# A change to a kernel

A Trainium2 kernel in Tile for eight cores. Each change is traced through the code before it is run; then its result is given, and at the end why.

## The inputs

From the reference program:

~~~python
kernel_name = 'mk_adj_preln_d2_adj_r2_3d5ef0'
~~~

The reference program's inputs, by name, type and shape, before any split over the cores:

~~~text
x: bfloat16 [3327, 256]
adj: bfloat16 [3327, 3327]
L0_gnn_W_sa: bfloat16 [256, 256]
L0_gnn_a_sa: bfloat16 [1, 512]
L0_gnn_W_gcnb: bfloat16 [256, 256]
L0_gnn_b_gcnb: bfloat16 [256]
L0_gnn_Wa: bfloat16 [1, 512]
L0_gnn_ba: bfloat16 [1]
L0_gnn_Wb: bfloat16 [1, 512]
L0_gnn_bb: bfloat16 [1]
L1_gnn_W_stack: bfloat16 [2, 256, 512]
~~~

## The kernel

This version passes the check below.

~~~python
import math
from contextlib import ExitStack
import concourse.bass as bass
import concourse.tile as tile
from concourse import mybir
BF = mybir.dt.bfloat16
F32 = mybir.dt.float32
ACTF = mybir.ActivationFunctionType
ALU = mybir.AluOpType
AX = mybir.AxisListType
R = 8
L = 416
NB = 26
GROUP = [list(range(8))]
CHUNKS = ((0, 256, 2, (0, 128)), (256, 160, 3, (256, 288)))
ROW0 = (0, 128, 256, 288)
def input_shard_spec():
    return {}
def split(lo, hi, n):
    return [(a, min(a + n, hi)) for a in range(lo, hi, n)]
def weave(main, side, every=1):
    for k, _ in enumerate(main):
        if k % every == every - 1:
            next(side, None)
def drain(gen):
    for _ in gen:
        pass
def kernel(tc: tile.TileContext, ins: dict, outs: list) -> None:
    nc = tc.nc
    x, adj = ins["x"], ins["adj"]
    out = outs[0]
    with ExitStack() as ctx:
        ctx.enter_context(
            tc.manual_schedule(
                engines={mybir.EngineType.PE, mybir.EngineType.Activation, mybir.EngineType.DVE, mybir.EngineType.Pool}
            )
        )
        const = ctx.enter_context(tc.tile_pool(name="const", bufs=1))
        work = ctx.enter_context(tc.tile_pool(name="work", bufs=2))
        big = ctx.enter_context(tc.tile_pool(name="big", bufs=1))
        rows = ctx.enter_context(tc.tile_pool(name="rows", bufs=2))
        psum = ctx.enter_context(tc.tile_pool(name="psum", bufs=2, space=bass.MemoryType.PSUM))
        def ps_s(dt=F32):
            return psum.tile([128, 512 if dt == F32 else 1024], dt, name="s", bufs=3)
        def ps_o():
            return psum.tile([128, 512], F32, name="o")
        def ps_m(dt=F32):
            return psum.tile([128, 512 if dt == F32 else 1024], dt, name="m")
        def ps_d():
            return psum.tile([128, 512], F32, name="d", bufs=1)
        pid = nc.sync.partition_id()
        off = nc.s_assert_within(
            nc.sync.snap(pid * L - ((pid + 1) >> 3)), 0, 2911, skip_runtime_bounds_check_because="partition_id is in range(8)"
        )
        xo = const.tile([128, 4, 256], BF, name="xo")
        nc.sync.dma_start(out=xo[:, 0:3, :], in_=x[bass.ds(off, 384), :].rearrange("(c p) d -> p c d", p=128))
        nc.sync.dma_start(out=xo[:, 3, :], in_=x[bass.ds(off + 288, 128), :])
        Wsa = const.tile([128, 2, 256], BF, name="Wsa")
        nc.scalar.dma_start(out=Wsa[:], in_=ins["L0_gnn_W_sa"].rearrange("(e p) k -> p e k", p=128))
        acol = const.tile([128, 2, 2], BF, name="acol")
        nc.scalar.dma_start(
            out=acol[:].rearrange("p t k -> p (t k)").unsqueeze(2), in_=ins["L0_gnn_a_sa"].rearrange("o (k p) -> p k o", p=128)
        )
        Araw = big.tile([128, 4, 3328], BF, name="Araw", tag="SA")
        Araw3 = Araw[0:32, 3, :]
        segs = ((0, 1664, 0), (1664, 2912, 1664), (2912, 3328, 2911))
        for lo, hi, src in segs:
            nc.sync.dma_start(
                out=Araw[:, 0:2, lo:hi], in_=adj[bass.ds(off, 256), src : src + hi - lo].rearrange("(c p) j -> p c j", p=128)
            )
        ident = const.tile([128, 128], BF, name="ident")
        nc.vector.memset(ident[:], 1.0)
        nc.gpsimd.affine_select(
            out=ident[:], in_=ident[:], compare_op=ALU.is_equal, fill=0.0, base=0, pattern=[[-1, 128]], channel_multiplier=1
        )
        mhalf = const.tile([128, 4], F32, name="mhalf")
        nc.vector.memset(mhalf[:], -0.5)
        lneps = const.tile([128, 1], F32, name="lneps")
        nc.vector.memset(lneps[:], math.log(1e-5))
        ones = const.tile([128, 128], BF, name="ones")
        nc.vector.memset(ones[:], 1.0)
        ones0 = const.tile([128, 1], BF, name="ones0")
        nc.vector.memset(ones0[:], 1.0)
        nc.vector.memset(ones0[0:1, :], 0.0)
        bgz = const.tile([128, 256], BF, name="bgz")
        nc.vector.memset(bgz[:], 0.0)
        def layernorm_relu(src, dst, cs):
            n = len(cs)
            st = work.tile([128, n, 6], F32, name="st")
            mv = work.tile([128, n, 2], F32, name="mv")
            for i, c in enumerate(cs):
                nc.vector.bn_stats(out=st[:, i, :], in_=src[:, c, :])
            for i, c in enumerate(cs):
                nc.vector.bn_aggr(out=mv[:, i, :], in_=st[:, i, :])
            ve = work.tile([128, n], F32, name="ve")
            nc.vector.tensor_scalar(out=ve[:].unsqueeze(2), in0=mv[:, :, 1:2], scalar1=1e-5, scalar2=None, op0=ALU.add)
            rs = work.tile([128, n], F32, name="rs")
            nc.gpsimd.tensor_tensor(out=rs[:], in0=ve[:], in1=mhalf[:, 0:n], op=ALU.pow)
            ctr = work.tile([128, n // 2, 256], F32, name="ctr")
            for i in range(1, n, 2):
                nc.vector.tensor_scalar(
                    out=ctr[:, i // 2, :], in0=src[:, cs[i], :], scalar1=mv[:, i, 0:1], scalar2=0.0, op0=ALU.subtract, op1=ALU.max
                )
            yield
            nb = work.tile([128, n], F32, name="nb")
            nc.vector.scalar_tensor_tensor(
                out=nb[:].unsqueeze(2), in0=mv[:, :, 0:1], scalar=-1.0, in1=rs[:].unsqueeze(2), op0=ALU.mult, op1=ALU.mult
            )
            for i, c in enumerate(cs):
                if i % 2 == 0:
                    nc.scalar.activation(out=dst[:, c, :], in_=src[:, c, :], func=ACTF.Relu, scale=rs[:, i : i + 1], bias=nb[:, i : i + 1])
                else:
                    nc.vector.tensor_scalar(out=dst[:, c, :], in0=ctr[:, i // 2, :], scalar1=rs[:, i : i + 1], scalar2=None, op0=ALU.mult)
        def rows_to_T(rowt, dst, ch):
            o, n, _, starts = CHUNKS[ch]
            pt = ps_m(BF)
            for e in range(2):
                for i, s0 in enumerate(starts):
                    nc.tensor.transpose(
                        pt[:, n * e + s0 - o : n * e + s0 - o + 128], rowt[:, 2 * ch + i, 128 * e : 128 * e + 128], ident[:]
                    )
            nc.vector.tensor_copy(out=dst, in_=pt[:, 0 : 2 * n].rearrange("p (e f) -> p e f", e=2))
        def exchange(pieces):
            names = list(dict.fromkeys(name for name, _, _ in pieces))
            with tc.collective(replica_groups=GROUP, shared_outs=[d for _, d, _ in pieces], sems=len(names)) as cc:
                sem = dict(zip(names, cc.sems))
                inc = dict.fromkeys(names, 0)
                for name, dst, src in pieces:
                    inc[name] += cc.remote_dma_broadcast_einops(dst, src, remote_sem=sem[name], repeat="R p f -> S p R f")
                for name in names:
                    cc.wait_inc(sem[name], inc[name], acquire=[d for k, d, _ in pieces if k == name])
        def row_pieces(rowt, ch):
            if ch == 0:
                t = rows.tile([128, R, 512], BF, name="yr0")
                return (t[:].rearrange("p r (c f) -> p r c f", c=2),), [("R0", t[:], rowt[:, 0:2, :].rearrange("p c f -> p (c f)"))]
            t = rows.tile([128, R, 256], BF, name="yr1")
            t3 = rows.tile([128, R, 256], BF, name="yr3", bufs=1)
            return (t[:], t3), [("R1", t[:], rowt[:, 2, :]), ("R1", t3[96:128, :, :], rowt[96:128, 3, :])]
        def row_rest(g):
            rem = rows.tile([128, 2, 256], BF, name="rem")
            for k in range(4):
                nc.gpsimd.tensor_copy(out=rem[32 * k : 32 * k + 32, :, :], in_=g[1][96:128, k::4, :])
            return g[0], rem
        def row_block(g0, g1, b, e):
            if b < 16:
                return g0[0][:, b // 2, b % 2, 128 * e : 128 * e + 128]
            if b < 24:
                return g1[0][:, b - 16, 128 * e : 128 * e + 128]
            return g1[1][:, b - 24, 128 * e : 128 * e + 128]
        Arem = big.tile([128, 3, 2, 128], BF, name="Arem")
        Arem3 = big.tile([32, 2, 128], BF, name="Arem3")
        AT = big.tile([128, NB, L], BF, name="AT")
        em = big.tile([128, NB, L], BF, name="em", tag="SB")
        def adj_cols(raw, rem, b):
            if b < 24:
                lo = L * (b // 2) + 128 * (b % 2) if b < 16 else L * (b - 16) + 256
                return raw[:, lo : lo + 128]
            return rem[:, b - 24, :]
        def transposed(pt, b0, b1, o, n, eng):
            ptv = pt[:, 0 : n * (b1 - b0)].rearrange("p (b f) -> p b f", f=n)
            eng(out=AT[:, b0:b1, o : o + n], in_=ptv)
        def remainder_cols(raw, rem):
            nc.gpsimd.tensor_copy(
                out=rem.rearrange("p k (r f) -> p (k r) f", f=32), in_=raw.rearrange("p (r f) -> p r f", f=L)[:, :, 384:416]
            )
        def transpose_adj0():
            order = [(0, 4), (4, 8), (16, 20), (8, 12), (12, 16), (20, 24), (24, 26)]
            for q, (b0, b1) in enumerate(order):
                pt = ps_s(BF)
                for b in range(b0, b1):
                    for c in range(2):
                        lo = 256 * (b - b0) + 128 * c
                        nc.tensor.transpose(pt[:, lo : lo + 128], adj_cols(Araw[:, c, :], Arem[:, c], b), ident[:])
                transposed(pt, b0, b1, 0, 256, nc.scalar.copy if q % 2 else nc.vector.tensor_copy)
                yield
        def transpose_adj1():
            for b0, b1 in split(0, NB, 8):
                pt = ps_s(BF)
                for b in range(b0, b1):
                    nc.tensor.transpose(pt[:, 128 * (b - b0) : 128 * (b - b0) + 128], adj_cols(Araw[:, 2, :], Arem[:, 2], b), ident[:])
                transposed(pt, b0, b1, 256, 128, nc.scalar.copy)
                yield
            pt = ps_s(BF)
            for b in range(NB):
                nc.tensor.transpose(pt[:, 32 * b : 32 * b + 32], adj_cols(Araw3, Arem3, b), ident[0:32, 0:32])
            transposed(pt, 0, NB, 384, 32, nc.scalar.copy)
            yield
        hrow = const.tile([128, 4, 256], BF, name="hrow")
        ln = layernorm_relu(xo, hrow, range(4))
        next(ln)
        WsT = const.tile([128, 2, 256], BF, name="WsT")
        pt = ps_m(BF)
        for k in range(2):
            for e in range(2):
                nc.tensor.transpose(pt[:, 256 * k + 128 * e : 256 * k + 128 * e + 128], Wsa[:, e, 128 * k : 128 * k + 128], ident[:])
        nc.vector.tensor_copy(out=WsT[:], in_=pt[:, 0:512].rearrange("p (k f) -> p k f", k=2))
        pv = ps_m()
        for e in range(2):
            for k in range(2):
                nc.tensor.matmul(
                    pv[:, 2 * e : 2 * e + 2], lhsT=WsT[:, k, 128 * e : 128 * e + 128], rhs=acol[:, :, k], start=k == 0, stop=k == 1
                )
        drain(ln)
        v2b = const.tile([128, 2, 2], BF, name="v2b")
        nc.vector.tensor_copy(out=v2b[:], in_=pv[:, 0:4].rearrange("p (e t) -> p e t", e=2))
        at0 = transpose_adj0()
        next(at0)
        hT = const.tile([128, 2, L], BF, name="hT")
        for ch, (o, n, _, _) in enumerate(CHUNKS):
            rows_to_T(hrow, hT[:, :, o : o + n], ch)
        psr = ps_m()
        for c in range(4):
            for e in range(2):
                nc.tensor.matmul(
                    psr[:, 2 * c : 2 * c + 2], lhsT=hT[:, e, ROW0[c] : ROW0[c] + 128], rhs=v2b[:, e, :], start=e == 0, stop=e == 1
                )
        slsr = const.tile([128, 4, 2], F32, name="slsr")
        nc.vector.tensor_copy(out=slsr[:], in_=psr[:, 0:8].rearrange("p (c t) -> p c t", t=2))
        sro = const.tile([128, 4], F32, name="sro")
        nc.vector.tensor_copy(out=sro[:].unsqueeze(2), in_=slsr[:, :, 1:2])
        srg = const.tile([128, R, 4], F32, name="srg")
        h0, p0 = row_pieces(hrow, 0)
        h1, p1 = row_pieces(hrow, 1)
        exchange([*p0, ("s", srg[:], sro[:]), *p1])
        nc.vector.tensor_copy(out=Araw[:, 2, 0:1], in_=hrow[:, 3, 0:1])
        nc.vector.tensor_copy(out=Araw3[:, 0:1], in_=hrow[0:32, 3, 0:1])
        for lo, hi, src in ((0, 2912, 0), segs[2]):
            nc.sync.dma_start(out=Araw[:, 2, lo:hi], in_=adj[bass.ds(off + 256, 128), src : src + hi - lo])
            nc.sync.dma_start(out=Araw3[:, lo:hi], in_=adj[bass.ds(off + 384, 32), src : src + hi - lo])
        Wg = const.tile([128, 2, 256], BF, name="Wg")
        nc.sync.dma_start(out=Wg[:], in_=ins["L0_gnn_W_gcnb"].rearrange("(e p) k -> p e k", p=128))
        wg = const.tile([128, 2, 2, 2], BF, name="wg")
        gb = const.tile([128, 2], BF, name="gb")
        for t, (wn, bn) in enumerate((("L0_gnn_Wa", "L0_gnn_ba"), ("L0_gnn_Wb", "L0_gnn_bb"))):
            nc.sync.dma_start(
                out=wg[:, :, :, t : t + 1].rearrange("p h e o -> p (h e) o"), in_=ins[wn].rearrange("o (k p) -> p k o", p=128)
            )
            nc.sync.dma_start(out=gb[:, t : t + 1], in_=ins[bn][:].unsqueeze(0).broadcast_to([128, 1]))
        nc.sync.dma_start(out=bgz[0:1, :], in_=ins["L0_gnn_b_gcnb"][:].unsqueeze(0))
        Wst = const.tile([128, 2, 2, 512], BF, name="Wst")
        nc.sync.dma_start(out=Wst[:], in_=ins["L1_gnn_W_stack"].rearrange("l (e p) k -> p l e k", p=128))
        vlB = const.tile([128, 2, 128], BF, name="vlB")
        nc.vector.tensor_copy(out=vlB[:], in_=v2b[:, :, 0:1].broadcast_to([128, 2, 128]))
        nc.vector.memset(Araw[:, 0:2, 2912:2913], 0.0)
        for c in range(2):
            remainder_cols(Araw[:, c, :], Arem[:, c])
        drain(at0)
        epsr = const.tile([128, 4], F32, name="epsr")
        nc.scalar.activation(out=epsr[:].unsqueeze(2), in_=slsr[:, :, 0:1], func=ACTF.Exp, scale=0.01, bias=lneps[:])
        psl = ps_m()
        for e in range(2):
            nc.tensor.matmul(psl[:, 0:L], lhsT=vlB[:, e, :], rhs=hT[:, e, :], start=e == 0, stop=e == 1)
        SL = const.tile([128, L], F32, name="SL")
        nc.scalar.activation(out=SL[:], in_=psl[:, 0:L], func=ACTF.Copy, scale=0.99)
        srall = const.tile([128, NB], F32, name="srall")
        nc.vector.tensor_copy(out=srall[:, 0:16].rearrange("p (r c) -> p r c", c=2), in_=srg[:, :, 0:2])
        nc.vector.tensor_copy(out=srall[:, 16:24], in_=srg[:, :, 2])
        for g in range(4):
            nc.vector.tensor_copy(out=srall[32 * g : 32 * g + 32, 24:26], in_=srg[96:128, g::4, 3])
        sr01 = const.tile([128, NB], F32, name="sr01")
        nc.vector.tensor_scalar(out=sr01[:], in0=srall[:], scalar1=0.01, scalar2=None, op0=ALU.mult)
        def edge_weights(ch):
            o, n, w, _ = CHUNKS[ch]
            late = None
            for b0, b1 in split(0, NB, w):
                k = b1 - b0
                v = work.tile([128, w, n], F32, name="v", tag="D", bufs=4)
                for b in range(b0, b1):
                    eng = nc.gpsimd if b % 3 == 2 else nc.vector
                    eng.tensor_scalar(
                        out=v[:, b - b0, :], in0=SL[:, o : o + n], scalar1=srall[:, b : b + 1], scalar2=sr01[:, b : b + 1],
                        op0=ALU.add, op1=ALU.max,
                    )
                ee = work.tile([128, w, n], BF, name="ee", tag="P", bufs=3)
                nc.scalar.activation(out=ee[:, 0:k, :], in_=v[:, 0:k, :], func=ACTF.Exp, scale=-1.0)
                mk = work.tile([128, w, n], BF, name="mk", tag="PA", bufs=3)
                nc.vector.tensor_scalar(out=mk[:, 0:k, :], in0=AT[:, b0:b1, o : o + n], scalar1=0.0, scalar2=None, op0=ALU.not_equal)
                if late is not None:
                    nc.vector.tensor_tensor(**late)
                late = dict(out=em[:, b0:b1, o : o + n], in0=ee[:, 0:k, :], in1=mk[:, 0:k, :], op=ALU.mult)
                yield
            nc.vector.tensor_tensor(**late)
        def weighted_sum(po, g0, g1, b, rhs, n, first, last):
            for e in range(2):
                nc.tensor.matmul(
                    po[:, n * e : n * e + n], lhsT=row_block(g0, g1, b, e), rhs=rhs,
                    start=first and e == 0, stop=last, skip_group_check=True,
                )
        def row_sums(pd, col, w, b, starts, o, first, last):
            for i, s0 in enumerate(starts):
                nc.tensor.matmul(
                    pd[:, col + i : col + i + 1], lhsT=w[:, s0 - o : s0 - o + 128], rhs=(ones0[:] if b == 14 else ones[:, 0:1]),
                    start=first and i == 0, stop=last, skip_group_check=True,
                )
        G = const.tile([128, 2, 2, 256], BF, name="G")
        def make_G(l):
            WT = work.tile([128, 4, 256], BF, name="WT", tag="t")
            for k0 in (0, 2):
                pt = ps_m(BF)
                for k in range(2):
                    for e in range(2):
                        nc.tensor.transpose(
                            pt[:, 256 * k + 128 * e : 256 * k + 128 * e + 128],
                            Wst[:, l, e, 128 * (k0 + k) : 128 * (k0 + k) + 128], ident[:],
                        )
                nc.scalar.copy(out=WT[:, k0 : k0 + 2, :], in_=pt[:, 0:512].rearrange("p (k f) -> p k f", k=2))
                yield
            pg = ps_m()
            for e in range(2):
                for kk in range(2):
                    nc.tensor.matmul(
                        pg[:, 256 * e : 256 * e + 256], lhsT=WT[:, kk, 128 * e : 128 * e + 128], rhs=WT[:, 2 + kk, :],
                        start=kk == 0, stop=kk == 1,
                    )
            nc.scalar.copy(out=G[:, l, :, :], in_=pg[:].rearrange("p (e f) -> p e f", e=2))
        x1 = const.tile([128, 4, 256], F32, name="x1")
        xh = const.tile([128, 4, 256], F32, name="xh")
        gbh = const.tile([128, 2], F32, name="gbh")
        yrow = const.tile([128, 4, 256], BF, name="yrow0")
        def publish(rowt, Tt, ch):
            n = CHUNKS[ch][1]
            rows_to_T(rowt, Tt[:], ch)
            ta = rows.tile([128, R, 2 * n], BF, name=f"yT{ch}", bufs=1)
            g, pieces = row_pieces(rowt, ch)
            exchange([(f"T{ch}", ta[:], Tt[:].rearrange("p e f -> p (e f)")), *pieces])
            return ta[:].rearrange("p r (e f) -> p r e f", e=2), g
        def T_rest(tv):
            remT = rows.tile([128, 2, 2, 128], BF, name="remT", bufs=1)
            for e in range(2):
                nc.gpsimd.tensor_copy(out=remT[:, e, :, :].rearrange("p k (r f) -> p (k r) f", f=32), in_=tv[:, :, e, 128:160])
            return remT
        def project(l, Tt, ch):
            n = CHUNKS[ch][1]
            QT = const.tile([128, 2, n], BF, name=f"QT{ch}")
            pq = ps_m()
            for e in range(2):
                for d in range(2):
                    nc.tensor.matmul(
                        pq[:, n * e : n * e + n], lhsT=G[:, l, d, 128 * e : 128 * e + 128], rhs=Tt[:, d, :], start=d == 0, stop=d == 1
                    )
            nc.scalar.copy(out=QT[:], in_=pq[:, 0 : 2 * n].rearrange("p (e f) -> p e f", e=2))
            return QT
        Tg, Rg, QTs = {}, {}, {}
        pD = ps_d()
        h1r = []
        def sum_neighbours(ch, store):
            o, n, _, _ = CHUNKS[ch]
            po = ps_o()
            for b in range(NB):
                if b == 16 and not h1r:
                    h1r.append(row_rest(h1))
                weighted_sum(po, h0, (h1r or [None])[0], b, AT[:, b, o : o + n], n, b == 0, b == NB - 1)
                if b % 2:
                    yield
            AhT = const.tile([128, 2, n], BF, name=f"AhT{ch}")
            nc.scalar.copy(out=AhT[:], in_=po[:, 0 : 2 * n].rearrange("p (e f) -> p e f", e=2))
            store.append(AhT)
        def sum_attention(ch, store):
            o, n, w, starts = CHUNKS[ch]
            po = ps_o()
            for b0, b1 in split(0, NB, w):
                for b in range(b0, b1):
                    weighted_sum(po, h0, h1r[0], b, em[:, b, o : o + n], n, b == 0, b == NB - 1)
                for b in range(b0, b1):
                    row_sums(pD, 2 * ch, em[:, b, o : o + n], b, starts, o, ch == 0 and b == 0, b == NB - 1)
                yield
            EhT = const.tile([128, 2, n], BF, name=f"EhT{ch}")
            nc.scalar.copy(out=EhT[:], in_=po[:, 0 : 2 * n].rearrange("p (e f) -> p e f", e=2))
            store.append(EhT)
        def gates(ch, AhT, store):
            o, n, w, starts = CHUNKS[ch]
            pg = ps_m()
            pb = ps_s()
            for i, s0 in enumerate(starts):
                s = slice(s0 - o, s0 - o + 128)
                for e in range(2):
                    nc.tensor.matmul(pg[:, 2 * i : 2 * i + 2], lhsT=hT[:, e, s0 : s0 + 128], rhs=wg[:, 1, e, :], start=e == 0, stop=False)
                for e in range(2):
                    nc.tensor.matmul(pg[:, 2 * i : 2 * i + 2], lhsT=AhT[:, e, s], rhs=wg[:, 0, e, :], start=False, stop=e == 1)
                for e in range(2):
                    nc.tensor.matmul(pb[:, 256 * i : 256 * i + 256], lhsT=AhT[:, e, s], rhs=Wg[:, e, :], start=e == 0, stop=False)
                nc.tensor.matmul(pb[:, 256 * i : 256 * i + 256], lhsT=ones[:], rhs=bgz[:], start=False, stop=True)
            yield
            g1 = work.tile([128, 2, 2], F32, name="g1")
            nc.vector.scalar_tensor_tensor(
                out=g1[:], in0=pg[:, 0:4].rearrange("p (c t) -> p c t", t=2), scalar=0.5,
                in1=gbh[:].unsqueeze(1).broadcast_to([128, 2, 2]), op0=ALU.mult, op1=ALU.add,
            )
            nc.scalar.activation(out=g1[:], in_=g1[:], func=ACTF.Tanh)
            yield
            g3 = work.tile([128, 2, 2], F32, name="g3")
            nc.vector.tensor_scalar(out=g3[:], in0=g1[:], scalar1=0.5, scalar2=0.5, op0=ALU.mult, op1=ALU.add)
            xb = work.tile([128, 2, 256], F32, name="xb", tag="t2")
            for i in range(2):
                nc.scalar.activation(out=xb[:, i, :], in_=pb[:, 256 * i : 256 * i + 256], func=ACTF.Copy, scale=g3[:, i, 1:2])
            store.extend((g3, xb))
        def conclude0(ch, EhT, g3, xb):
            o, n, w, starts = CHUNKS[ch]
            rd = work.tile([128, 2], F32, name="rd")
            nc.vector.tensor_tensor(out=rd[:], in0=pD[:, 2 * ch : 2 * ch + 2], in1=epsr[:, 2 * ch : 2 * ch + 2], op=ALU.add)
            nc.vector.reciprocal(out=rd[:], in_=rd[:])
            ga = work.tile([128, 2], F32, name="ga")
            nc.vector.tensor_tensor(out=ga[:].unsqueeze(2), in0=g3[:, :, 0:1], in1=rd[:].unsqueeze(2), op=ALU.mult)
            pa = ps_s()
            for i, s0 in enumerate(starts):
                for e in range(2):
                    nc.tensor.matmul(
                        pa[:, 256 * i : 256 * i + 256], lhsT=EhT[:, e, s0 - o : s0 - o + 128], rhs=Wsa[:, e, :], start=e == 0, stop=e == 1
                    )
            yield
            z = work.tile([128, 2, 256], F32, name="z", tag="t")
            for i in range(2):
                nc.vector.scalar_tensor_tensor(
                    out=z[:, i, :], in0=pa[:, 256 * i : 256 * i + 256], scalar=ga[:, i : i + 1], in1=xb[:, i, :], op0=ALU.mult, op1=ALU.add
                )
                nc.scalar.activation(out=z[:, i, :], in_=z[:, i, :], func=ACTF.Tanh, scale=0.5)
            yield
            for i in range(2):
                c = 2 * ch + i
                nc.vector.scalar_tensor_tensor(out=x1[:, c, :], in0=z[:, i, :], scalar=0.5, in1=xh[:, c, :], op0=ALU.mult, op1=ALU.add)
            ln = layernorm_relu(x1, yrow, (2 * ch, 2 * ch + 1))
            next(ln)
            yield
            drain(ln)
            yield
            Tt = const.tile([128, 2, n], BF, name=f"yTo{ch}", bufs=2)
            Tg[ch], Rg[ch] = publish(yrow, Tt, ch)
            yield
            QTs[ch] = project(0, Tt, ch)
        nc.vector.memset(Araw[:, 2:3, 2912:2913], 0.0)
        nc.vector.memset(Araw3[:, 2912:2913], 0.0)
        nc.vector.tensor_scalar(out=gbh[:], in0=gb[:], scalar1=0.5, scalar2=None, op0=ALU.mult)
        remainder_cols(Araw[:, 2, :], Arem[:, 2])
        remainder_cols(Araw3, Arem3[:])
        a0, a1, e0, e1, gx0, gx1 = [], [], [], [], [], []
        ew0 = edge_weights(0)
        ah0 = sum_neighbours(0, a0)
        for _ in range(8):
            next(ah0)
        for _ in range(6):
            next(ew0)
        drain(ah0)
        drain(transpose_adj1())
        mg = make_G(0)
        drain(mg)
        ga0 = gates(0, a0[0], gx0)
        weave(ew0, ga0, 2)
        drain(ga0)
        for c in range(4):
            nc.gpsimd.tensor_scalar(out=xh[:, c, :], in0=xo[:, c, :], scalar1=0.5, scalar2=None, op0=ALU.add)
        drain(sum_attention(0, e0))
        ew1 = edge_weights(1)
        ah1 = sum_neighbours(1, a1)
        c0 = conclude0(0, e0[0], *gx0)
        next(c0)
        for _ in range(2):
            next(ew1)
            next(ah1)
            next(ah1)
        next(c0)
        for _ in range(2):
            next(ew1)
            next(ah1)
            next(ah1)
        next(c0)
        next(ew1)
        for _ in range(2):
            next(ah1)
        next(c0)
        next(ew1)
        drain(ah1)
        ga1 = gates(1, a1[0], gx1)
        se1 = sum_attention(1, e1)
        next(ga1)
        next(se1)
        next(c0)
        next(ew1)
        next(se1)
        next(ga1)
        drain(c0)
        next(se1)
        drain(ew1)
        drain(ga1)
        drain(se1)
        c1 = conclude0(1, e1[0], *gx1)
        mg = make_G(1)
        next(c1)
        next(mg)
        next(c1)
        next(mg)
        next(c1)
        drain(mg)
        pending = c1
        PARTS = ((0, 16), (16, NB))
        def attention_layer(l, yin, pending):
            Ss = [
                big.tile([128, NB, CHUNKS[0][1]], F32, name="S0", tag="SA"),
                big.tile([128, NB, CHUNKS[1][1]], F32, name="S1", tag="SB"),
            ]
            runs, mx, al, po, carry, den, remT, Rr = {}, {}, {}, {}, {}, {}, [], []
            pd = ps_d()
            RR = {}
            def scores(ch, part):
                o, n, w, _ = CHUNKS[ch]
                S = Ss[ch]
                lo, hi = PARTS[part]
                half = (hi - lo) // 2
                run = work.tile([128, half, n], BF, name="run")
                done, late = 0, None
                for u0, u1 in split(lo, hi, w):
                    ps = ps_s()
                    for b in range(u0, u1):
                        for e in range(2):
                            if b < 16:
                                lhsT = Tg[0][:, b // 2, e, 128 * (b % 2) : 128 * (b % 2) + 128]
                            elif b < 24:
                                lhsT = Tg[1][:, b - 16, e, 0:128]
                            else:
                                lhsT = remT[0][:, e, b - 24, :]
                            nc.tensor.matmul(
                                ps[:, n * (b - u0) : n * (b - u0) + n], lhsT=lhsT, rhs=QTs[ch][:, e, :], start=e == 0, stop=e == 1
                            )
                    nc.scalar.copy(out=S[:, u0:u1, :], in_=ps[:, 0 : n * (u1 - u0)].rearrange("p (b f) -> p b f", f=n))
                    if late is not None:
                        nc.vector.tensor_tensor(**late)
                        late = None
                    ready = max(0, u1 - lo - half)
                    if ready - done >= 2 * w or (ready > done and u1 == hi):
                        late = dict(
                            out=run[:, done:ready, :], in0=S[:, lo + done : lo + ready, :],
                            in1=S[:, lo + half + done : lo + half + ready, :], op=ALU.max,
                        )
                        done = ready
                    yield
                nc.vector.tensor_tensor(**late)
                runs[ch, part] = run
            def row_max(ch, part):
                o, n, w, starts = CHUNKS[ch]
                run = runs[ch, part]
                k = run.shape[1]
                while k > 1:
                    h = k // 2
                    nc.vector.tensor_tensor(out=run[:, 0:h, :], in0=run[:, 0:h, :], in1=run[:, k - h : k, :], op=ALU.max)
                    k -= h
                yield
                pm = ps_m(BF)
                for i, s0 in enumerate(starts):
                    nc.tensor.transpose(pm[:, 128 * i : 128 * i + 128], run[:, 0, s0 - o : s0 - o + 128], ident[:])
                mcol = work.tile([128, 2], F32, name="mcol", bufs=4)
                nc.vector.tensor_reduce(out=mcol[:], in_=pm[:, 0:256].rearrange("p (c f) -> p c f", c=2), axis=AX.X, op=ALU.max)
                if part:
                    nc.vector.tensor_tensor(out=mcol[:], in0=mcol[:], in1=mx[ch, 0][0][:], op=ALU.max)
                mB = work.tile([128, 2, 128], BF, name="mB")
                nc.vector.tensor_copy(out=mB[:], in_=mcol[:].unsqueeze(2).broadcast_to([128, 2, 128]))
                yield
                pM = ps_m()
                for i, s0 in enumerate(starts):
                    nc.tensor.matmul(pM[:, s0 - o : s0 - o + 128], lhsT=mB[:, i, :], rhs=ident[:], start=True, stop=True)
                M = work.tile([128, n], F32, name=f"M{ch}")
                nc.scalar.copy(out=M[:], in_=pM[:, 0:n])
                mx[ch, part] = mcol, M
                yield
                if part:
                    a = work.tile([128, n], F32, name="al")
                    nc.vector.tensor_tensor(out=a[:], in0=mx[ch, 0][1][:], in1=M[:], op=ALU.subtract)
                    nc.scalar.activation(out=a[:], in_=a[:], func=ACTF.Exp)
                    ac = work.tile([128, 2], F32, name="ac")
                    nc.vector.tensor_tensor(out=ac[:], in0=mx[ch, 0][0][:], in1=mcol[:], op=ALU.subtract)
                    nc.scalar.activation(out=ac[:], in_=ac[:], func=ACTF.Exp)
                    al[ch] = a, ac
            def rescale(ch):
                o, n, w, starts = CHUNKS[ch]
                a, ac = al[ch]
                cy = work.tile([128, 2, n], BF, name="carry")
                nc.vector.tensor_tensor(
                    out=cy[:], in0=po[ch, 0][:, 0 : 2 * n].rearrange("p (e f) -> p e f", e=2),
                    in1=a[:].unsqueeze(1).broadcast_to([128, 2, n]), op=ALU.mult,
                )
                dn = work.tile([128, 2], F32, name="den")
                nc.vector.tensor_tensor(out=dn[:], in0=pd[:, 4 * ch : 4 * ch + 2], in1=ac[:], op=ALU.mult)
                carry[ch], den[ch] = cy, dn
            groups = [
                (ch, part, b0, b1) for ch in range(2) for part in range(2) for b0, b1 in split(*PARTS[part], 2 * CHUNKS[ch][2])
            ]
            def attend():
                Ds, Ps, PAs = {}, {}, {}
                for t in range(len(groups) + 2):
                    if t < len(groups):
                        ch, part, b0, b1 = groups[t]
                        o, n, w, _ = CHUNKS[ch]
                        k = b1 - b0
                        D = work.tile([128, 2 * w, n], BF, name="D", tag="D", bufs=4)
                        eng = nc.gpsimd if t % 2 else nc.vector
                        eng.tensor_tensor(
                            out=D[:, 0:k, :], in0=Ss[ch][:, b0:b1, :],
                            in1=mx[ch, part][1][:].unsqueeze(1).broadcast_to([128, k, n]), op=ALU.subtract,
                        )
                        P = work.tile([128, 2 * w, n], BF, name="P", tag="P", bufs=3)
                        nc.scalar.activation(out=P[:, 0:k, :], in_=D[:, 0:k, :], func=ACTF.Exp)
                        Ps[t] = P
                    if 0 <= t - 1 < len(groups):
                        ch, part, b0, b1 = groups[t - 1]
                        o, n, w, _ = CHUNKS[ch]
                        k = b1 - b0
                        PA = work.tile([128, 2 * w, n], BF, name="PA", tag="PA", bufs=3)
                        nc.vector.tensor_tensor(out=PA[:, 0:k, :], in0=Ps[t - 1][:, 0:k, :], in1=AT[:, b0:b1, o : o + n], op=ALU.mult)
                        PAs[t - 1] = PA
                    if 0 <= t - 2 < len(groups):
                        ch, part, b0, b1 = groups[t - 2]
                        o, n, w, starts = CHUNKS[ch]
                        lo, hi = PARTS[part]
                        if b0 == lo:
                            po[ch, part] = ps_o()
                        for b in range(b0, b1):
                            row_sums(pd, 4 * ch + 2 * part, Ps[t - 2][:, b - b0, :], b, starts, o, t == 2 and b == 0, b == hi - 1)
                        if part and not Rr:
                            Rr.append(row_rest(RR[1]))
                        for b in range(b0, b1):
                            weighted_sum(
                                po[ch, part], RR[0], (Rr or [None])[0], b, PAs[t - 2][:, b - b0, :], n, b == lo, not part and b == hi - 1
                            )
                        if part and b1 == hi:
                            for e in range(2):
                                nc.tensor.matmul(
                                    po[ch, 1][:, n * e : n * e + n], lhsT=ident[:], rhs=carry[ch][:, e, :],
                                    start=False, stop=True, skip_group_check=True,
                                )
                    yield
            yrn = const.tile([128, 4, 256], BF, name=f"yrow{l + 1}")
            def conclude(ch):
                o, n, w, starts = CHUNKS[ch]
                rd = work.tile([128, 2], F32, name="rd")
                nc.vector.tensor_tensor(out=rd[:], in0=pd[:, 4 * ch + 2 : 4 * ch + 4], in1=den[ch][:], op=ALU.add)
                nc.vector.reciprocal(out=rd[:], in_=rd[:])
                oT = const.tile([128, 2, n], BF, name=f"oT{ch}")
                nc.scalar.copy(out=oT[:], in_=po[ch, 1][:, 0 : 2 * n].rearrange("p (e f) -> p e f", e=2))
                yield
                pw = ps_m()
                for i, s0 in enumerate(starts):
                    for d in range(2):
                        nc.tensor.matmul(
                            pw[:, 256 * i : 256 * i + 256], lhsT=oT[:, d, s0 - o : s0 - o + 128], rhs=Wst[:, l, d, 0:256],
                            start=d == 0, stop=d == 1,
                        )
                t = work.tile([128, 2, 256], F32, name="t", tag="t")
                for i in range(2):
                    c = 2 * ch + i
                    nc.vector.scalar_tensor_tensor(
                        out=t[:, i, :], in0=pw[:, 256 * i : 256 * i + 256], scalar=rd[:, i : i + 1], in1=yin[:, c, :],
                        op0=ALU.mult, op1=ALU.add,
                    )
                for i in range(2):
                    c = 2 * ch + i
                    if l == 0:
                        nc.vector.scalar_tensor_tensor(
                            out=yrn[:, c, :], in0=t[:, i, :], scalar=0.01, in1=t[:, i, :], op0=ALU.mult, op1=ALU.max
                        )
                    else:
                        t2 = work.tile([128, 256], F32, name="t2", tag="t2")
                        nc.vector.scalar_tensor_tensor(out=t2[:], in0=t[:, i, :], scalar=0.01, in1=t[:, i, :], op0=ALU.mult, op1=ALU.max)
                        nc.vector.tensor_tensor(out=yrn[:, c, :], in0=t2[:], in1=x1[:, c, :], op=ALU.add)
                yield
                if l == 0:
                    Tt = const.tile([128, 2, n], BF, name=f"yTo{ch}", bufs=2)
                    Tg[ch], Rg[ch] = publish(yrn, Tt, ch)
                    yield
                    QTs[ch] = project(1, Tt, ch)
                    return
                g, pieces = row_pieces(yrn, ch)
                exchange(pieces)
                o7 = out[0 : 7 * L, :].rearrange("(r n) d -> r n d", n=L)
                o8 = out[7 * L - 1 : 8 * L - 1, :]
                if ch == 0:
                    for c in range(2):
                        nc.sync.dma_start(out=o7[:, 128 * c : 128 * c + 128, :].rearrange("r p d -> p r d"), in_=g[0][:, 0:7, c, :])
                    nc.sync.dma_start(out=o8[0:256, :].rearrange("(c p) d -> p c d", p=128), in_=g[0][:, 7, :, :])
                else:
                    nc.sync.dma_start(out=o7[:, 256:384, :].rearrange("r p d -> p r d"), in_=g[0][:, 0:7, :])
                    nc.scalar.dma_start(out=o7[:, 384:416, :].rearrange("r p d -> p r d"), in_=g[1][96:128, 0:7, :])
                    nc.scalar.dma_start(out=o8[256:384, :], in_=g[0][:, 7, :])
                    nc.sync.dma_start(out=o8[384:416, :], in_=g[1][96:128, 7, :])
            s00 = scores(0, 0)
            next(pending, None)
            next(s00)
            next(pending, None)
            drain(pending)
            RR.update(Rg)
            drain(s00)
            r00 = row_max(0, 0)
            next(r00)
            weave(scores(1, 0), r00, 2)
            drain(r00)
            r10 = row_max(1, 0)
            next(r10)
            remT.append(T_rest(Tg[1]))
            weave(scores(0, 1), r10, 2)
            drain(r10)
            at = attend()
            s11 = scores(1, 1)
            r01 = row_max(0, 1)
            next(at)
            next(r01)
            next(s11)
            next(at)
            next(r01)
            next(s11)
            next(at)
            next(r01)
            next(s11)
            next(at)
            drain(r01)
            drain(s11)
            r11 = row_max(1, 1)
            next(at)
            next(r11)
            next(at)
            rescale(0)
            next(r11)
            next(at)
            next(r11)
            next(at)
            drain(r11)
            next(at)
            c0 = conclude(0)
            next(c0)
            next(at)
            next(c0)
            next(at)
            next(at)
            rescale(1)
            next(c0, None)
            next(at)
            drain(c0)
            drain(at)
            pending = conclude(1)
            next(pending)
            next(pending)
            return yrn, pending
        y1, pending = attention_layer(0, yrow, pending)
        _, pending = attention_layer(1, y1, pending)
        drain(pending)
~~~

## The check

Each version is built for the chip and then run in the instruction-level simulator with its race detector on. The run must end, and the outputs must be finite and agree with the reference within bounds. A version can fail by a data race, a semaphore race, a deadlock, NaN or inf, wrong values, a read of memory that it has not written, or a refusal by the build. The simulator fills memory that was never written with NaN and refuses most reads of bytes that still belong to an earlier tile. Tile gives a tile its slot at its first write; tiles of one tag take their slots in the order in which the code first writes them, while other ready work may be reordered; a deadlock over slots is found when the kernel is built.

## Change 1, to the kernel above

~~~diff
--- before.py
+++ after.py
@@ -241,10 +241,10 @@
         nc.sync.dma_start(out=Wst[:], in_=ins["L1_gnn_W_stack"].rearrange("l (e p) k -> p l e k", p=128))
         vlB = const.tile([128, 2, 128], BF, name="vlB")
         nc.vector.tensor_copy(out=vlB[:], in_=v2b[:, :, 0:1].broadcast_to([128, 2, 128]))
-        nc.vector.memset(Araw[:, 0:2, 2912:2913], 0.0)
         for c in range(2):
             remainder_cols(Araw[:, c, :], Arem[:, c])
         drain(at0)
+        nc.vector.memset(AT[0:1, 14, 0:256], 0.0)
         epsr = const.tile([128, 4], F32, name="epsr")
         nc.scalar.activation(out=epsr[:].unsqueeze(2), in_=slsr[:, :, 0:1], func=ACTF.Exp, scale=0.01, bias=lneps[:])
         psl = ps_m()
@@ -347,8 +347,6 @@
             o, n, _, _ = CHUNKS[ch]
             po = ps_o()
             for b in range(NB):
-                if b == 16 and not h1r:
-                    h1r.append(row_rest(h1))
                 weighted_sum(po, h0, (h1r or [None])[0], b, AT[:, b, o : o + n], n, b == 0, b == NB - 1)
                 if b % 2:
                     yield
@@ -427,59 +425,60 @@
             Tg[ch], Rg[ch] = publish(yrow, Tt, ch)
             yield
             QTs[ch] = project(0, Tt, ch)
-        nc.vector.memset(Araw[:, 2:3, 2912:2913], 0.0)
-        nc.vector.memset(Araw3[:, 2912:2913], 0.0)
-        nc.vector.tensor_scalar(out=gbh[:], in0=gb[:], scalar1=0.5, scalar2=None, op0=ALU.mult)
-        remainder_cols(Araw[:, 2, :], Arem[:, 2])
-        remainder_cols(Araw3, Arem3[:])
+        def steps(gen, n):
+            for _ in range(n):
+                next(gen, None)
         a0, a1, e0, e1, gx0, gx1 = [], [], [], [], [], []
         ew0 = edge_weights(0)
         ah0 = sum_neighbours(0, a0)
-        for _ in range(8):
-            next(ah0)
-        for _ in range(6):
-            next(ew0)
+        steps(ah0, 8)
+        steps(ew0, 3)
+        remainder_cols(Araw[:, 2, :], Arem[:, 2])
+        remainder_cols(Araw3, Arem3[:])
+        h1r.append(row_rest(h1))
+        steps(ah0, 4)
+        steps(ew0, 2)
+        weave(transpose_adj1(), ew0)
         drain(ah0)
-        drain(transpose_adj1())
-        mg = make_G(0)
-        drain(mg)
+        steps(ew0, 1)
+        weave(make_G(0), ew0)
+        nc.vector.tensor_scalar(out=gbh[:], in0=gb[:], scalar1=0.5, scalar2=None, op0=ALU.mult)
         ga0 = gates(0, a0[0], gx0)
-        weave(ew0, ga0, 2)
+        next(ga0)
+        steps(ew0, 1)
+        next(ga0)
+        drain(ew0)
         drain(ga0)
+        nc.gpsimd.memset(AT[0:1, 14, 256:L], 0.0)
+        ew1 = edge_weights(1)
+        weave(sum_attention(0, e0), ew1, 2)
         for c in range(4):
             nc.gpsimd.tensor_scalar(out=xh[:, c, :], in0=xo[:, c, :], scalar1=0.5, scalar2=None, op0=ALU.add)
-        drain(sum_attention(0, e0))
-        ew1 = edge_weights(1)
         ah1 = sum_neighbours(1, a1)
         c0 = conclude0(0, e0[0], *gx0)
+        steps(ah1, 2)
         next(c0)
-        for _ in range(2):
-            next(ew1)
-            next(ah1)
-            next(ah1)
+        steps(ah1, 2)
         next(c0)
-        for _ in range(2):
-            next(ew1)
-            next(ah1)
-            next(ah1)
+        steps(ew1, 1)
+        steps(ah1, 3)
         next(c0)
-        next(ew1)
-        for _ in range(2):
-            next(ah1)
+        steps(ew1, 1)
+        steps(ah1, 3)
         next(c0)
-        next(ew1)
+        steps(ew1, 1)
+        steps(ah1, 2)
+        next(c0)
+        drain(ew1)
         drain(ah1)
+        se1 = sum_attention(1, e1)
         ga1 = gates(1, a1[0], gx1)
-        se1 = sum_attention(1, e1)
-        next(ga1)
-        next(se1)
-        next(c0)
-        next(ew1)
-        next(se1)
+        steps(se1, 2)
         next(ga1)
         drain(c0)
-        next(se1)
-        drain(ew1)
+        steps(se1, 2)
+        next(ga1)
+        steps(se1, 2)
         drain(ga1)
         drain(se1)
         c1 = conclude0(1, e1[0], *gx1)
@@ -504,10 +503,10 @@
                 o, n, w, _ = CHUNKS[ch]
                 S = Ss[ch]
                 lo, hi = PARTS[part]
-                half = (hi - lo) // 2
-                run = work.tile([128, half, n], BF, name="run")
-                done, late = 0, None
-                for u0, u1 in split(lo, hi, w):
+                run = work.tile([128, w, n], BF, name="run")
+                units = split(lo, hi, w)
+                late = []
+                for q, (u0, u1) in enumerate(units):
                     ps = ps_s()
                     for b in range(u0, u1):
                         for e in range(2):
@@ -521,27 +520,28 @@
                                 ps[:, n * (b - u0) : n * (b - u0) + n], lhsT=lhsT, rhs=QTs[ch][:, e, :], start=e == 0, stop=e == 1
                             )
                     nc.scalar.copy(out=S[:, u0:u1, :], in_=ps[:, 0 : n * (u1 - u0)].rearrange("p (b f) -> p b f", f=n))
-                    if late is not None:
-                        nc.vector.tensor_tensor(**late)
-                        late = None
-                    ready = max(0, u1 - lo - half)
-                    if ready - done >= 2 * w or (ready > done and u1 == hi):
-                        late = dict(
-                            out=run[:, done:ready, :], in0=S[:, lo + done : lo + ready, :],
-                            in1=S[:, lo + half + done : lo + half + ready, :], op=ALU.max,
-                        )
-                        done = ready
+                    for args in late:
+                        nc.vector.tensor_tensor(**args, op=ALU.max)
+                    late = []
+                    k = u1 - u0
+                    if q % 2 and k == w:
+                        if q == 1:
+                            late.append(dict(out=run[:], in0=S[:, lo:u0, :], in1=S[:, u0:u1, :]))
+                        else:
+                            pair = work.tile([128, w, n], BF, name="pair")
+                            late.append(dict(out=pair[:], in0=S[:, u0 - w : u0, :], in1=S[:, u0:u1, :]))
+                            late.append(dict(out=run[:], in0=run[:], in1=pair[:]))
+                    elif q == len(units) - 1 or units[q + 1][1] - units[q + 1][0] < w:
+                        late.append(dict(out=run[:, 0:k, :], in0=run[:, 0:k, :], in1=S[:, u0:u1, :]))
                     yield
-                nc.vector.tensor_tensor(**late)
+                for args in late:
+                    nc.vector.tensor_tensor(**args, op=ALU.max)
                 runs[ch, part] = run
             def row_max(ch, part):
                 o, n, w, starts = CHUNKS[ch]
                 run = runs[ch, part]
-                k = run.shape[1]
-                while k > 1:
-                    h = k // 2
-                    nc.vector.tensor_tensor(out=run[:, 0:h, :], in0=run[:, 0:h, :], in1=run[:, k - h : k, :], op=ALU.max)
-                    k -= h
+                for k in range(1, w):
+                    nc.vector.tensor_tensor(out=run[:, 0, :], in0=run[:, 0, :], in1=run[:, k, :], op=ALU.max)
                 yield
                 pm = ps_m(BF)
                 for i, s0 in enumerate(starts):
@@ -584,19 +584,28 @@
             ]
             def attend():
                 Ds, Ps, PAs = {}, {}, {}
+                def minus_max(t):
+                    ch, part, b0, b1 = groups[t]
+                    o, n, w, _ = CHUNKS[ch]
+                    D = work.tile([128, 2 * w, n], BF, name="D", tag="D", bufs=5)
+                    eng = nc.gpsimd if t % 2 else nc.vector
+                    eng.tensor_tensor(
+                        out=D[:, 0 : b1 - b0, :], in0=Ss[ch][:, b0:b1, :],
+                        in1=mx[ch, part][1][:].unsqueeze(1).broadcast_to([128, b1 - b0, n]), op=ALU.subtract,
+                    )
+                    Ds[t] = D
                 for t in range(len(groups) + 2):
                     if t < len(groups):
                         ch, part, b0, b1 = groups[t]
                         o, n, w, _ = CHUNKS[ch]
                         k = b1 - b0
-                        D = work.tile([128, 2 * w, n], BF, name="D", tag="D", bufs=4)
-                        eng = nc.gpsimd if t % 2 else nc.vector
-                        eng.tensor_tensor(
-                            out=D[:, 0:k, :], in0=Ss[ch][:, b0:b1, :],
-                            in1=mx[ch, part][1][:].unsqueeze(1).broadcast_to([128, k, n]), op=ALU.subtract,
-                        )
+                        if t not in Ds:
+                            minus_max(t)
+                        ahead = t + 2 - (t + 1) % 2
+                        if ahead < len(groups) and ahead not in Ds and groups[ahead][:2] in mx:
+                            minus_max(ahead)
                         P = work.tile([128, 2 * w, n], BF, name="P", tag="P", bufs=3)
-                        nc.scalar.activation(out=P[:, 0:k, :], in_=D[:, 0:k, :], func=ACTF.Exp)
+                        nc.scalar.activation(out=P[:, 0:k, :], in_=Ds[t][:, 0:k, :], func=ACTF.Exp)
                         Ps[t] = P
                     if 0 <= t - 1 < len(groups):
                         ch, part, b0, b1 = groups[t - 1]
@@ -605,6 +614,7 @@
                         PA = work.tile([128, 2 * w, n], BF, name="PA", tag="PA", bufs=3)
                         nc.vector.tensor_tensor(out=PA[:, 0:k, :], in0=Ps[t - 1][:, 0:k, :], in1=AT[:, b0:b1, o : o + n], op=ALU.mult)
                         PAs[t - 1] = PA
+                    yield
                     if 0 <= t - 2 < len(groups):
                         ch, part, b0, b1 = groups[t - 2]
                         o, n, w, starts = CHUNKS[ch]
@@ -613,7 +623,7 @@
                             po[ch, part] = ps_o()
                         for b in range(b0, b1):
                             row_sums(pd, 4 * ch + 2 * part, Ps[t - 2][:, b - b0, :], b, starts, o, t == 2 and b == 0, b == hi - 1)
-                        if part and not Rr:
+                        if part and b1 == NB and not Rr:
                             Rr.append(row_rest(RR[1]))
                         for b in range(b0, b1):
                             weighted_sum(
@@ -680,56 +690,75 @@
                     nc.scalar.dma_start(out=o8[256:384, :], in_=g[0][:, 7, :])
                     nc.sync.dma_start(out=o8[384:416, :], in_=g[1][96:128, 7, :])
             s00 = scores(0, 0)
+            steps(s00, 2)
             next(pending, None)
-            next(s00)
-            next(pending, None)
+            steps(s00, 2)
             drain(pending)
             RR.update(Rg)
             drain(s00)
             r00 = row_max(0, 0)
             next(r00)
-            weave(scores(1, 0), r00, 2)
+            s10 = scores(1, 0)
+            steps(s10, 3)
+            next(r00)
+            steps(s10, 2)
             drain(r00)
+            drain(s10)
             r10 = row_max(1, 0)
             next(r10)
             remT.append(T_rest(Tg[1]))
-            weave(scores(0, 1), r10, 2)
+            s01 = scores(0, 1)
+            steps(s01, 3)
+            next(r10)
+            steps(s01, 1)
+            at = attend()
+            next(at)
             drain(r10)
-            at = attend()
+            drain(s01)
+            next(at)
             s11 = scores(1, 1)
             r01 = row_max(0, 1)
-            next(at)
             next(r01)
             next(s11)
             next(at)
+            next(at)
+            next(s11)
             next(r01)
+            next(at)
             next(s11)
             next(at)
             next(r01)
-            next(s11)
-            next(at)
-            drain(r01)
+            next(at)
             drain(s11)
             r11 = row_max(1, 1)
-            next(at)
             next(r11)
             next(at)
+            drain(r01)
+            next(at)
+            next(r11)
+            next(at)
+            next(at)
+            next(r11)
+            next(at)
+            next(at)
             rescale(0)
-            next(r11)
-            next(at)
-            next(r11)
-            next(at)
             drain(r11)
+            next(at)
+            next(at)
+            next(at)
+            next(at)
             next(at)
             c0 = conclude(0)
             next(c0)
             next(at)
             next(c0)
             next(at)
+            next(c0, None)
+            next(at)
+            next(at)
+            next(at)
             next(at)
             rescale(1)
-            next(c0, None)
-            next(at)
             drain(c0)
             drain(at)
             pending = conclude(1)
~~~

### Trace

1. The diff, hunk by hunk.
 - H1: the zeroing of `Araw[:, 0:2, 2912:2913]` goes; `nc.vector.memset(AT[0:1, 14, 0:256], 0.0)` comes after `drain(at0)`.
 - H2: `h1r.append(row_rest(h1))` leaves `sum_neighbours`.
 - H3: the layer-0 order is rewritten with `steps`; the `Araw` and `Araw3` zeroings go; `nc.gpsimd.memset(AT[0:1, 14, 256:L], 0.0)` comes.
 - H4: in `scores`, `run` shrinks to `[128, w, n]` and a `pair` tile appears.
 - H5: `row_max` folds `w` planes.
 - H6: `attend` gains `minus_max`, tag `D` goes to `bufs=5`, and a second `yield` appears.
 - H7: the `row_rest(RR[1])` condition gains `b1 == NB`.
 - H8: the attention order is rewritten around two yields per trip.

2. H1: does the zero still land on the duplicated column? Padded column 2912 is 416*7, which `adj_cols` gives to b = 14, row 0 of the transposed block. Chunk 0 of `AT` is written by `transpose_adj0`, whose fifth group is (12, 16), and `drain(at0)` precedes the memset. Chunk 1 is written by `transpose_adj1`, exhausted as the main generator of `weave`, before the Pool memset. `ew1` and `ah1` both come after that memset. Every reader of either half therefore follows its zeroing in the traced order. An SBUF memset starting at partition 0 is legal on both engines.

3. H2 and H3: is `h1r` filled in time? `ah0` yields after each odd b, so `steps(ah0, 8)` covers b = 0..15. `h1r.append(row_rest(h1))` runs next, and `steps(ah0, 4)` then covers b = 16..23. The first use with b >= 16 finds a real pair.

4. H3 counts. `ew0` has 13 units: 3 + 2, then 5 from `transpose_adj1` (four groups and the tail), 1, then 2 from `make_G`, which is 13; the following `steps(ew0, 1)` issues the last `late`. `ew1` has 9 units: `weave(..., 2)` over 13 trips gives 6, then three singles, then a drain. `ah1` takes 2+2+3+3+2 = 12 of 13 trips, then a drain. `c0` gets five nexts and a drain, and `xh` is written before the third. `e0[0]`, `a0[0]` and `a1[0]` exist when they are indexed. No missing producer here.

5. H4 and H5: does `run` cover every block?
 - Chunk 0, part 0 has 8 units: q = 1 seeds `run`, and q = 3, 5, 7 go through `pair`.
 - Chunk 0, part 1 has 5 units: q = 1, q = 3, and q = 4 by `q == len(units) - 1`.
 - Chunk 1, part 0 has 6 units: q = 1, q = 3, then q = 4 because unit 5 has length 1, then q = 5 with k = 1.
 - Chunk 1, part 1 has 4 units: q = 1, then q = 2 because unit 3 is short, then q = 3.

 All blocks enter the maximum, and `for k in range(1, w)` folds two or three planes into plane 0. `run` falls from at most 4096 to 1024 bytes per buffer, which outweighs `pair` and the fifth `D` buffer.

6. H6: which groups exist, and does `minus_max` find its maximum? `split` gives t = 0..3 for chunk 0, part 0; t = 4..6 for part 1 as (16,20), (20,24), (24,26); t = 7..9 for chunk 1, part 0; t = 10, 11 for part 1 as (16,22), (22,26). `ahead` is 1, 3, 3, 5, 5, ... The seventh `next(at)` is the first half of t = 3 and follows the third `next(r01)`, which sets `mx[0, 1]`; D4 comes at the ninth. The lookups resolve. `v` keeps `bufs=4` on tag `D` while `attend` asks for 5; the Trainium skill does not say how the pool treats that, and no verdict is hung on it.

7. H7: what does group 4 receive as its second row source? The lines are `if part and b1 == NB and not Rr: Rr.append(row_rest(RR[1]))` and then `weighted_sum(po[ch, part], RR[0], (Rr or [None])[0], b, ...)`. `Rr` starts as `[]`, and only that append fills it. Groups 0..3 have part = 0 and b < 16, where `row_block` returns from `g0[0]`, so `None` is harmless there. Group 4 is (0, 1, 16, 20): part is 1, b1 is 20 and NB is 26, so nothing is appended and the argument is `None`.

8. Following that call: `weighted_sum` evaluates `row_block(g0, g1, b, e)` with b = 16 and g1 = `None`. The test `b < 16` is false, `b < 24` is true, and the line is `return g1[0][:, b - 16, 128 * e : 128 * e + 128]`. Indexing `None` raises a TypeError while the kernel is being traced. The old condition `part and not Rr` filled `Rr` at group 4, before its first use.

9. Is that path reached? Group 4 is consumed at t = 6, second half, which is the 14th `next(at)`. Counting H8: one before `drain(r10)`, one after `drain(s01)`, then the 3rd to 13th up to `rescale(0)`, and the 14th just after `drain(r11)`. The code between runs: `rescale(0)` finds `po[0, 0]` complete from the 12th (group 3) and `al[0]` from `drain(r01)`. `RR` holds both chunks through `RR.update(Rg)` after `drain(pending)`. Nothing between them appends to `Rr`, so the call is reached in the first `attention_layer`.

10. Remaining places, briefly. After t = 6 the order has `conclude(0)` following the 18th next, the second half of t = 8, where group 6 closes `po[0, 1]`. That ordering would be consistent, but tracing does not get there.

11. Weighing. The one certain fault is in step 8: it depends on no schedule, and it stops kernel construction in Python before any instruction is simulated. The mixed `bufs` on tag `D` is merely unsettled and would also be a build matter. The forecast is that the build fails with a subscript of `None` in `row_block` at group (16, 20).

Verdict before the run: the build refuses it (chance of passing: 3 in 100).

### Result

The version was refused by the build.

~~~text
AssertionError: In a pool, same tags must have the same bufs, align_bytes and offset, but bufs 5 != 4 or align_bytes 32 != 32 or offset None != None for D
~~~

## Trying a fix

The message says that two tiles of one pool under tag `D` ask for different `bufs`: 5 for the new tile against 4 registered, while alignment and offset agree. In pool `work`, `edge_weights` makes `v` with `tag="D", bufs=4`; `minus_max` later makes `D` with `bufs=5`. The change raised only the second. Step 6 saw the pair but left it unsettled. The repair tried gives both five; returning `D` to four would undo part of the change. The refusal comes at D0, before the fault of steps 7 and 8: with `b1 == NB`, groups 4 and 5 pass `None` to `row_block`. Blocks 16 to 23 need only `g1[0]`, which `RR[1]` already holds as `row_rest` would return it. Passing `RR[1]` until `Rr` fills keeps the delay; group 6 fills it before b = 24.

~~~diff
--- before.py
+++ after.py
@@ -265,5 +265,5 @@
             for b0, b1 in split(0, NB, w):
                 k = b1 - b0
-                v = work.tile([128, w, n], F32, name="v", tag="D", bufs=4)
+                v = work.tile([128, w, n], F32, name="v", tag="D", bufs=5)
                 for b in range(b0, b1):
                     eng = nc.gpsimd if b % 3 == 2 else nc.vector
@@ -628,5 +628,5 @@
                         for b in range(b0, b1):
                             weighted_sum(
-                                po[ch, part], RR[0], (Rr or [None])[0], b, PAs[t - 2][:, b - b0, :], n, b == lo, not part and b == hi - 1
+                                po[ch, part], RR[0], (Rr or [RR[1]])[0], b, PAs[t - 2][:, b - b0, :], n, b == lo, not part and b == hi - 1
                             )
                         if part and b1 == hi:
~~~

Both makers of tag `D` then ask for five slots, and every group finds a row source. `RR` is filled before group 0 is consumed. Per partition the fifth slot costs 2048 bytes, while `run` and `pair` together take 4096 where `run` took 8192, so space falls by 2048. The reordered `attend` queues and the late `row_rest` could still hide a slot deadlock or a race, but the recounted order shows each release before the reuse. A pass is likely. Chance of passing: 84 in 100.

The patched version passed the check.

The pass confirms both hunks together: the build accepts tag `D`, and group 4 finds its rows. Neither hunk was run alone, and the patched version was not run on a chip. The patch cures the refusal. The change keeps its fifth `D` slot and its late `row_rest`; the price is that `v` also asks for five slots. The printed code shows no third `tile()` call under tag `D`.

## Why change 1 failed

The rule that decides the case comes from the message: within one pool, every tile of one tag declares the same `bufs`, `align_bytes` and `offset`; here only `bufs` differed. Before the change both makers of tag `D` in pool `work` wrote four, which protected these lines.

The second fault has its own rule: a plain Python subscript needs a real object when the kernel is traced. The old condition `part and not Rr` supplied one at the first group with part 1. No run showed this fault alone, since the refusal came before it.

On a chip. The build refuses this version, so no program exists and nothing reaches a chip.

The trace in hindsight. The forecast that the build refuses was right. Its cause was not the one reported: steps 7 and 8 decided it, on the `None` source, which by the code is a real fault but comes later.

Step 6 printed the true cause, "`v` keeps `bufs=4` on tag `D` while `attend` asks for 5", and left it open; the result settles it as a refusal.

Step 9, "the call is reached in the first `attention_layer`", is false: the AssertionError came instead of the TypeError, so building stopped before the fourteenth `next(at)`, likely at the first.

Step 11, "The one certain fault is in step 8", is false: the unequal `bufs` is equally certain and is met first. Its forecast that "the build fails with a subscript of `None`" is false too.

To carry over. When a change alters `bufs`, `align_bytes` or `offset` on a tile, or moves a tile to another tag, find every other `tile()` call with that tag in the same pool, whether the tag is written out or taken by default, and check that these values are equal; order the faults that a call raises while the kernel is being traced by which call is traced first.
